# A change to a kernel

A Trainium2 kernel in raw Bass. Each change is traced through the code before it is run; then its result is given, and at the end why.

## The inputs

From the reference program:

~~~python
kernel_name = 'mk_adaln_ffn_d1_seqx_r2_bef02c'
_drawn_inputs = setup_inputs
def setup_inputs(seed: int=0):
    np.random.seed(seed)
    _w = jnp.asarray
    def _rec_inputs():
        import jax
        import jax.numpy as jnp
        _rk = jax.random.key(seed)
        x = -0.000125 + 0.9999 * jax.random.normal(jax.random.fold_in(_rk, 1), (8, 512, 2048), jnp.float32)
        _lenS = 512 - jax.random.randint(jax.random.fold_in(_rk, 7), (8,), 0, max(1, 512 // 4) + 1, jnp.int32)
        _lenS2 = 512 - jax.random.randint(jax.random.fold_in(_rk, 8), (8,), 0, max(1, 512 // 4) + 1, jnp.int32)
        itok_B_3_7 = jax.random.randint(jax.random.fold_in(_rk, 11), (8,), 3, 8, jnp.int32)
        return (x, itok_B_3_7)
    x, itok_B_3_7 = _rec_inputs()
    def _L0_cond_setup():
        import jax, jax.numpy as jnp
        import numpy as np
        RANK = 16
        ALPHA = 16.0
        SCALING = ALPHA / RANK
        N_ADAPTERS = 8
        IN_F = 2048
        OUT_F = 2048
        BATCH = 4
        SEQ = 1024
        key = jax.random.key(seed)
        kx, ka, kb, ki = jax.random.split(key, 4)
        x = jax.random.normal(kx, (BATCH, SEQ, IN_F), dtype=jnp.float32)
        A = jax.random.normal(ka, (N_ADAPTERS, OUT_F, RANK), dtype=jnp.float32) * 0.02
        B = jax.random.normal(kb, (N_ADAPTERS, RANK, IN_F), dtype=jnp.float32) * 0.02
        adapter_ids = jax.random.randint(ki, (BATCH,), 0, N_ADAPTERS, dtype=jnp.int32)
        return {'x': x, 'A': A, 'B': B, 'adapter_ids': adapter_ids}
    _L0_cond_all = _L0_cond_setup()
    _L0_cond_in = {k: v for k, v in _L0_cond_all.items() if k in ('A', 'B')}
    del _L0_cond_all
    def _L0_ffn_setup():
        import jax, jax.numpy as jnp
        import numpy as np
        TOP_K = 2
        SCALING = 32.0 / 64.0
        key = jax.random.key(seed)
        ks = jax.random.split(key, 6)
        Bsz, S, Din, Dout, R, E = (4, 1024, 2048, 2048, 64, 16)
        x = jax.random.normal(ks[0], (Bsz, S, Din), dtype=jnp.float32)
        base_w = jax.random.normal(ks[1], (Dout, Din), dtype=jnp.float32) * 0.02
        base_b = jax.random.normal(ks[2], (Dout,), dtype=jnp.float32) * 0.02
        A = jax.random.normal(ks[3], (R, Din), dtype=jnp.float32) * (1.0 / np.sqrt(Din))
        B = jax.random.normal(ks[4], (E, Dout, R), dtype=jnp.float32) * 0.02
        router_w = jax.random.normal(ks[5], (E, Din), dtype=jnp.float32) * 0.02
        return {'x': x, 'base_w': base_w, 'base_b': base_b, 'A': A, 'B': B, 'router_w': router_w}
    _L0_ffn_all = _L0_ffn_setup()
    _L0_ffn_in = {k: v for k, v in _L0_ffn_all.items() if k in ('base_w', 'base_b', 'A', 'B', 'router_w')}
    del _L0_ffn_all
    return {'x': x, 'itok_B_3_7': itok_B_3_7, 'L0_cond_A': _L0_cond_in['A'], 'L0_cond_B': _L0_cond_in['B'], 'L0_ffn_base_w': _L0_ffn_in['base_w'], 'L0_ffn_base_b': _L0_ffn_in['base_b'], 'L0_ffn_A': _L0_ffn_in['A'], 'L0_ffn_B': _L0_ffn_in['B'], 'L0_ffn_router_w': _L0_ffn_in['router_w']}
def setup_inputs(seed=0):
    import zlib
    import numpy as np
    out = dict(_drawn_inputs(seed))
    spreads = {}
    factors = {'L0_ffn_base_b': 2.768, 'L0_ffn_A': 8.0, 'L0_ffn_B': 8.0, 'L0_ffn_router_w': 8.0}
    for name, (base, spread) in spreads.items():
        noise = np.random.default_rng([zlib.crc32(name.encode()), seed]).standard_normal(out[name].shape)
        drawn = base * np.exp(spread * noise) if base else spread * noise
        out[name] = jnp.asarray(drawn.astype(out[name].dtype))
    for name, factor in factors.items():
        out[name] = (out[name] * factor).astype(out[name].dtype)
    return out
~~~

## The kernel

This version passes the check below. Parts that the changes do not touch are left out, as marked.

~~~python
from contextlib import ExitStack
import concourse.bass as bass
from concourse import mybir
F32 = mybir.dt.float32
F32R = mybir.dt.float32r
I32 = mybir.dt.int32
U32 = mybir.dt.uint32
ALU = mybir.AluOpType
ACT = mybir.ActivationFunctionType
AX = mybir.AxisListType
P = 128
BANK = 512
RING = 8
XRING = 8
def adaln_ffn(nc, x, itok, cond_A, cond_B, base_w, base_b, ffn_A, ffn_B, router_w, out):
    NB, T, D = x.shape
    NAD, _, RK = cond_A.shape
    E, O, R = ffn_B.shape
    NT = T // P
    NC = D // BANK
    KD = D // P
    KC = KD // NC
    OC = O // BANK
    EH = E // 2
    NP = E // 2
    MT = OC * NT
    assert T == BANK and NB * RK == P and NAD * RK == P and 2 * R == P and EH * RK == P and D == O
    W_GROUPS = O // (NT * P)
    PIECES = 2 * W_GROUPS
    NW = PIECES * KD
    TB_R, TB = 2 * RK, 3 * RK
    SQ = 32
    RS = (R + E + SQ - 1) // SQ
    NQ = P // SQ
    BK = 2 * RK
    ET = BANK // P
    EG = 4
    GROUPS = E // EG * OC
    PER_C = E // EG
    WB = 4
    WN = BANK // 2
# ... lines 42 to 50 left out
    with ExitStack() as ctx:
        def sb(name, shape, dt=F32):
            return ctx.enter_context(nc.sbuf_tensor(name, shape, dt))
        def sem(name):
            return ctx.enter_context(nc.semaphore(name))
        def f32(ap):
            return ap.bitcast(F32)
        g_dram = nc.dram_tensor("g_hilo", (2, P, O), F32, kind="Internal").ap()
# ... lines 59 to 62 left out
        with (nc.sbuf_tensor("early", [P, 2, RING, WN], F32) as early,
              nc.sbuf_tensor("early_u", [P, 2, 2, EG, ET * R], F32) as early_u):
# ... lines 65 to 71 left out
        xT = sb("xT", [P, XRING, T])
# ... lines 73 to 76 left out
        bxp = tmp[:, 0, :]
        bx = sb("bx", [P, T])
        ident = sb("ident", [P, P])
        spread = sb("spread", [P, 2, P], F32R)
# ... lines 81 to 87 left out
        ssum = sb("ssum", [P, NT])
        rs = sb("rs", [P, NT])
        top = sb("top", [P, NT, 8])
        xh = xT[:, :, :].rearrange("p a (h m) -> p (a h) m", h=2)
        sel = xT[:, 0, 0:NT * 2 * E].rearrange("p (t k e) -> p t k e", t=NT, k=2)
        comb = xT[:, 1, 0:NT * E].rearrange("p (t e) -> p t e", t=NT)
        wt2 = xT[:, 1, 128:128 + 2 * NT].rearrange("p (t k) -> p t k", t=NT)
        topf = xT[:, 1, 256:256 + 2 * NT].rearrange("p (t k) -> p t k", t=NT)
        topi = xT[:, 1, 384:384 + 8 * NT].bitcast(U32).rearrange("p (t k) -> p t k", t=NT)
        combk = xT[:, 2:4, :].rearrange("p a (t e k) -> p (a t) e k", e=E, k=RK)
        flat = bexpT[:, :, :, :].rearrange("p c a o -> p (c a o)")
        def carve(at, n):
            return flat[:, at:at + n]
        conda_q = carve(0, D).rearrange("p (n f) -> p n f", n=NAD)
# ... lines 102 to 111 left out
        BR = O // P
# ... lines 113 to 116 left out
        ps = ctx.enter_context(nc.psum_tensor("ps", [P, 8, BANK], F32))
        HB, ACC, MISC, BXB = 2, 4, 6, 7
# ... lines 119 to 135 left out
        s_xe, s_bxq = sem("x_transposed"), sem("bx_products")
        s_bxhi, s_bxlo = sem("bx_partial_hi"), sem("bx_partial_lo")
        s_bxp, s_lg, s_rep, s_bx = sem("bx_partial"), sem("logits"), sem("bx_spread"), sem("bx_copied")
        s_lm, s_exp, s_comb, s_ct = sem("logits_minus_max"), sem("exp"), sem("comb"), sem("comb_transposed")
# ... lines 140 to 145 left out
        DVE_PER_FRONT = 17
        def need(eng, s, v):
            if v > 0:
                eng.wait_ge(s, v)
        class Batch:
            def __init__(self, n):
                self.n, self.half, self.q = n, n // 2, n % 2
        def batches(step):
            for n in range(NB):
                step(Batch(n), Batch(n + 1) if n + 1 < NB else None)
        def is_last(f):
            return f.n + 1 >= NB
        X_AT = {82 + 3 * j // 2: j for j in range(KD)}
        BX_AFTER = {90: 4, 101: 8}
        SLOT_AT = {103: 8, 106: 9, 109: 10, 112: 11, 115: 12, 119: 13, 123: 14}
        SLOT_LAG = 4
        GA_AFTER, SEL_AFTER = 42, 62
        BT_AT, FA_AT, GA_AT, SEL_AT = 24, 36, 56, 72
        H_AFTER = 122
        E_AT = {30: 0, 50: 1, 62: 2, 74: 3, 82: 4, 88: 5, 92: 6, 99: 7, 107: 8, 116: 9}
        E_LATE = {0: 10, 1: 11, 2: 12, 3: 13, 5: 14, 6: 15}
        E_SLOT = (0, 1, 2, 4, 3, 0, 1, 2, 0, 1, 3, 4, 5, 6, 0, 1)
        E_LOAD_AT = {31: 3, 32: 4, 51: 5, 62: 6, 63: 7, 89: 8, 93: 9, 102: 10, 103: 11, 106: 12, 110: 13, 117: 14, 120: 15}
        PIECE_AT, X0_AT = {26: 5, 51: 6, 64: 7}, 32
        GLO_AT = 40
        XRES_AT, XQ_AT = {81: 0, 97: 1, 112: 2, 119: 3}, 108
        EB = 0
        WIDE_FROM = 2 * NT
        def e_bank(g):
            return EB if g >= len(E_AT) or g % 2 else HB
        def e_where(g):
            return g // PER_C, g % 2, g // 2 % 2
        def e_users(g):
            return [k for k in range(g) if E_SLOT[k] == E_SLOT[g]]
# ... lines 180 to 191 left out
        def load_small(eng, qs):
            for q in qs:
                eng.dma_start(ffna_q[q * SQ:(q + 1) * SQ, 0:R // SQ, :], ffna_v[q]).then_inc(s_small, 16)
                eng.dma_start(ffna_q[q * SQ:q * SQ + E, R // SQ, :], router_w[:, q * BANK:(q + 1) * BANK])\
                   .then_inc(s_small, 16)
        def load_cond_b(eng, qs):
            for q in qs:
                eng.dma_start(condb_q[q * SQ:(q + 1) * SQ], condb_v[q]).then_inc(s_condb, 16)
        T_FIRST = {m: (2 * m, 2 * m + 1) for m in range(8)}
        T_AHEAD = {12: (0,), 13: (1,), 14: (2,), 15: (3, 4)}
        T_AT = {0: (5, 6), 1: (7,), 4: (8, 9), 5: (10, 11), 6: (12, 13), 7: (14, 15)}
        REFILL_AT = {4: 0, 8: 1}
        def bx_before(m):
            return {4: range(0, KD), 8: range(KD, 2 * KD)}.get(m, ())
        def ring_place(f, j):
            return (j + KD // 2) % KD if f.n > 1 else j
        H_LO_AT = 1
        BXP_AT = 8
        SPREAD_AT, MAX_AT, EXP_AT, TOP_AT, COMB_AT, COMBK_AT = 9, 9, 9, 10, 11, 12
        REP_AT, CT_AT = 10, 13
        UP_AT = {13: 0, 14: 1}
        def load_xquad(eng, b, g, qs):
            for q in qs:
                eng.dma_start(xquad[q * SQ:(q + 1) * SQ, g], x_q[b, g, q]).then_inc(s_xquad[g], 16)
        def load_x0(eng, qs):
            for q in qs:
                eng.dma_start(xquad0[q * SQ:(q + 1) * SQ], x_0[q]).then_inc(s_x0[q // 2], 16)
        def load_w(eng, n, qs):
            need(eng, s_wt, (n - WB + 1) * KD)
            for q in qs:
                eng.dma_start(w_in[n % WB][q * SQ:(q + 1) * SQ], w_q[n, q]).then_inc(s_load[q // 2][n % WB], 16)
        def load_xres(eng, b, c):
            eng.dma_start(xres[:, :, c * BANK:(c + 1) * BANK],
                          x_v[b, :, :, c * BANK:(c + 1) * BANK]).then_inc(s_xres[c], 16)
        def load_first_xres(eng, k, h):
            eng.wait_ge(s_wt, (5 + k % 2) * KD)
            half = slice(h * (P // 2), (h + 1) * (P // 2))
            ts, cols = slice(k % 2 * 2, k % 2 * 2 + 2), slice(k // 2 * 2 * BANK, (k // 2 + 1) * 2 * BANK)
            eng.dma_start(xres[half, ts, cols], x_v[0, half, ts, cols]).then_inc(s_xres[k], 16)
        def xquad_free(eng, f, g):
            eng.wait_ge(s_xe, (2 * f.n + g + 1) * KD)
        def load_cond_a(eng, h):
            half = slice(h * (P // 2), (h + 1) * (P // 2))
            eng.dma_start(conda_q[half], condA_q[half]).then_inc(s_conda, 16)
        def tile_bank(n, m):
            return (ACC, ACC + 1)[m % 2] if n * MT + m < WIDE_FROM else (ACC, ACC + 1, EB, EB + 1)[m % 4]
        def adapter(eng, b):
            return eng.value_load(tok[0:1, b:b + 1], min_val=0, max_val=NAD - 1)
        block = ctx.enter_context(nc.Block())
        @block.sync
        def _(sp):
            def store_g(g):
                sp.wait_ge(s_glo, g + 1)
                sp.dma_start(g_dram[:, :, g * BANK:(g + 1) * BANK].rearrange("l p o -> p l o"),
                             g_out[g]).then_inc(s_gst[g], 16)
# ... lines 247 to 305 left out
            def step(b, f):
                for c in range(OC):
                    if f is None and c == OC - 1:
                        for t in range(NT):
                            sp.wait_ge(s_out, b.n * MT + NT * c + t + 1)
                            sp.dma_start(out_v[b.n, :, t, c * BANK:(c + 1) * BANK],
                                         xres[:, t, c * BANK:(c + 1) * BANK]).then_inc(s_store[c], 16)
                        continue
                    if f is not None and c < 2 and not is_last(f):
                        xquad_free(sp, f, c)
                        load_xquad(sp, f.n + 1, c, range(0, NQ // 2))
                    sp.wait_ge(s_out, b.n * MT + NT * (c + 1))
                    sp.dma_start(out_v[b.n, :, :, c * BANK:(c + 1) * BANK],
                                 xres[:, :, c * BANK:(c + 1) * BANK]).then_inc(s_store[c], 16)
                    if f is None:
                        continue
                    load_gm(f.n, c)
                    if c > 0:
                        reload(b, f, c - 1)
                if f is not None:
                    reload(b, f, OC - 1)
            def reload(b, f, c):
                sp.wait_ge(s_store[c], b.n * 16 + 16)
                load_xres(sp, f.n, c)
# ... lines 330 to 333 left out
        def _(pool):
            pool.memset(ffna_q[:, R // SQ, :], 0.0).then_inc(s_const, 1)
            pool.wait_ge(s_const, 1)
            pool.memset(ident[:, :], 0.0).then_inc(s_idn, 1)
            pool.wait_ge(s_idn, 1)
            pool.affine_select(out=ident[:, :], in_=ident[:, :], compare_op=ALU.not_equal, fill=1.0, base=0,
                               pattern=[[-1, P]], channel_multiplier=1).then_inc(s_idn, 1)
            fills = [(f32(gm_r[64:P, :]), 0.0), (table[:, :, :], 0.0), (f32(sbx_r[64:P, :, :]), 1.0)]
            pool.wait_ge(s_idn, 2)
            for n, (where, value) in enumerate(fills):
                pool.memset(where, value).then_inc(s_const, 1)
                pool.wait_ge(s_const, n + 2)
            pool.iota(iota_e[:, :], [[1, E]], base=0, channel_multiplier=0,
                      allow_small_or_imprecise_dtypes=True).then_inc(s_iota, 1)
            pool.wait_ge(s_iota, 1)
            pool.wait_ge(s_tok, 16)
            ids = [adapter(pool, b) for b in range(NB)]
            pool.wait_ge(s_bias, 16)
            pool.tensor_copy(bias_n[:, 1, :].bitcast(F32R), bias_n[:, 0, :]).then_inc(s_biashi, 1)
            pool.wait_ge(s_biashi, 1)
            pool.tensor_tensor(bias_n[:, 2, :].bitcast(F32R), bias_n[:, 0, :], bias_n[:, 1, :], ALU.subtract)\
                .then_inc(s_biaslo, 1)
            pool.wait_ge(s_bT, KC)
            pool.wait_ge(s_biaslo, 1)
            for b in range(NB):
                pool.tensor_copy(bT[:, :, b // 2, b % 2 * RK:(b % 2 + 1) * RK],
                                 bT_all[:, :, bass.ds(ids[b], 1), :].rearrange("p j n k -> p j (n k)"))\
                    .then_inc(s_bsel, 1)
            def front(f):
                pool.wait_ge(s_table, 4)
                need(pool, s_h, (f.n - 1) * 2 * OC)
                need(pool, s_lg, f.n - 1)
                pool.tensor_copy(cur[:, f.q, :], table[:, f.n, :]).then_inc(s_cur, 1)
                pool.wait_ge(s_cur, f.n + 1)
                pool.wait_ge(s_sbhi, f.n + 1)
                pool.tensor_tensor(sbx_r[32:64, f.q, :], bx[32:64, :], f32(sbx_r[32:64, f.q, :]), ALU.subtract)\
                    .then_inc(s_sblo, 1)
                pool.wait_ge(s_sblo, f.n + 1)
                if f.n == 0:
                    pool.wait_ge(s_ef, max(g for g in range(GROUPS) if E_SLOT[g] == 2) + 1)
                for h in range(2):
                    pool.wait_ge(s_uhi, f.n * 2 + h + 1)
                    pool.tensor_tensor(u_r[:, f.q, 1, h, :], tmp[:, h, :], f32(u_r[:, f.q, 0, h, :]),
                                       ALU.subtract).then_inc(s_ulo, 1)
            pool.wait_ge(s_biaslo, 1)
            front(Batch(0))
            def step(b, f):
                if f is not None:
                    front(f)
            batches(step)
        @block.scalar
        def _(act):
            def copy(dst, src):
                return act.activation(dst, src, ACT.Copy)
# ... lines 388 to 402 left out
            def copy_experts(g):
                act.wait_ge(s_ef, g + 1)
                for at, there, count in ((0, s_a, NB), (0, s_bT, KC), (1, s_fat, 2), (1, s_sm, 1),
                                         (2, s_xe, 2 * KD)):
                    if g == PER_C * at:
                        act.wait_ge(there, count)
                c, q, i = e_where(g)
                src = ps[:, e_bank(g):e_bank(g) + 2, :].rearrange("p b o -> p (b o)")\
                    .rearrange("p (a h m) -> p a m h", a=EG, h=2)
                dst = bexpT[q * R:(q + 1) * R, c, i * EG:(i + 1) * EG, :].rearrange("r a (m h l) -> r l a m h", h=2, l=2)
                for l in range(2):
                    ins = copy(dst[:, l], src[l * R:(l + 1) * R])
                ins.then_inc(s_ec, 1)
            def last_g_hi():
                g = W_GROUPS - 1
                act.wait_ge(s_wmm, NW)
                act.wait_ge(s_ulo, 2)
                copy(g_out[g][:, 0, :].bitcast(F32R), ps[:, ACC + g % 2, :]).then_inc(s_ghi, 1)
            def h_hi(b, c):
                for h in range(2):
                    act.wait_ge(s_h, (b.n * OC + c) * 2 + h + 1)
                    if h == 0:
                        need(act, s_acc, (b.n * OC + c - 1) * NT)
                    copy(h_r[:, c % 2, 0, h, :], ps[:, HB + h, :]).then_inc(s_hhi, 1)
            def slot(f, m, refill=True):
                if refill and m in REFILL_AT and not is_last(f):
                    xquad_free(act, f, REFILL_AT[m])
                    load_xquad(act, f.n + 1, REFILL_AT[m], range(NQ // 2, NQ))
                if m == BXP_AT:
                    act.wait_ge(s_bxq, (f.n + 1) * 2 * KD)
                    if f.n < 2:
                        act.wait_ge(s_gst[2 * f.n + 1], 16)
                    need(act, s_ulo, f.n * 2)
                    copy(bxp, ps[:, BXB, :]).then_inc(s_bxp, 1)
                    need(act, s_rep, f.n)
                    copy(bxs_r[:, 0, :], ps[:, BXB, :]).then_inc(s_bxhi, 1)
                if m == EXP_AT:
                    act.wait_ge(s_lm, f.n + 1)
                    act.activation(ex[:, :, :], ex[:, :, :], ACT.Exp).then_inc(s_exp, 1)
                if m == REP_AT:
                    act.wait_ge(s_rep, f.n + 1)
                    need(act, s_up, f.n * 2)
                    need(act, s_sblo, f.n)
                    copy(bx[:, :], ps[:, BXB, :]).then_inc(s_bx, 1)
                    act.wait_ge(s_bx, f.n + 1)
                    need(act, s_acc, (f.n - 1) * MT)
                    copy(sbx_r[0:64, f.q, :], bx[0:64, :]).then_inc(s_sbhi, 1)
                if m == COMBK_AT:
                    act.wait_ge(s_comb, f.n + 1)
                    for a in range(2):
                        copy(combk[:, 2 * a:2 * a + 2].rearrange("p t e k -> p (t e) k"),
                             comb[:, 2 * a:2 * a + 2].rearrange("p t e -> p (t e)").unsqueeze(2)
                             .to_broadcast([P, 2 * E, RK])).then_inc(s_combk, 1)
                if m in UP_AT:
                    h = UP_AT[m]
                    act.wait_ge(s_up, f.n * 2 + h + 1)
                    if f.n == 1:
                        act.wait_ge(s_ef, GROUPS)
                    copy(u_r[:, f.q, 0, h, :], tmp[:, h, :]).then_inc(s_uhi, 1)
            first = Batch(0)
            for n in range(NW):
# ... lines 464 to 474 left out
                if n in E_AT:
                    copy_experts(E_AT[n])
                if n in SLOT_AT:
                    if SLOT_AT[n] in UP_AT:
                        act.wait_ge(s_gst[2], 16)
                    slot(first, SLOT_AT[n], False)
            act.wait_ge(s_wmm, NW)
            h_hi(first, 0)
            last_g_hi()
            act.wait_ge(s_wt, NW)
            load_xquad(act, 1, 1, (2, 3))
            def step(b, f):
                for c in range(OC):
                    for t in range(NT):
                        if t == H_LO_AT:
                            if c < OC - 1:
                                h_hi(b, c + 1)
                            elif f is not None:
                                h_hi(f, 0)
                        if b.n == 0 and c * NT + t in E_LATE:
                            copy_experts(E_LATE[c * NT + t])
                        if f is not None:
                            slot(f, c * NT + t)
            batches(step)
        @block.vector
        def _(dve):
# ... lines 501 to 511 left out
            def take_a():
                dve.wait_ge(s_conda, 32)
                for b in range(NB):
                    dve.tensor_copy(a_t[:, :, b * RK:(b + 1) * RK],
                                    conda_q[:, bass.ds(ids[b], 1), :].rearrange("p n (r k) -> p (n r) k", k=RK))\
                       .then_inc(s_a, 1)
            def ffna_transposes():
                dve.wait_ge(s_small, 2 * NQ * 16)
                by_r = ffna_q.rearrange("p t (l r) -> p r t l", l=SQ)
                to_r = ffnaT.rearrange("p r (t l) -> p r t l", l=SQ)
                for h in range(2):
                    part = slice(h * KD // 2, (h + 1) * KD // 2)
                    dve.transpose(to_r[:, part], by_r[:, part]).then_inc(s_fat, 1)
# ... lines 525 to 534 left out
            def b_transposes():
                dve.wait_ge(s_condb, 16 * NQ)
                for i in range(KC):
                    dve.transpose(bT_all[:, 4 * i:4 * i + 4, :, :].rearrange("p j n k -> p j (n k)")
                                  .rearrange("p j (t l) -> p j t l", l=SQ),
                                  condb_q[:, :, i * P:(i + 1) * P].rearrange("p t (j l) -> p j t l", l=SQ))\
                       .then_inc(s_bT, 1)
# ... lines 542 to 557 left out
            def take_g(g):
                dve.wait_ge(s_wmm, (g + 1) * 2 * KD)
                if g >= 2:
                    dve.wait_ge(s_gst[g - 2], 16)
                dve.tensor_copy(g_out[g][:, 0, :].bitcast(F32R), ps[:, ACC + g % 2, :]).then_inc(s_ghi, 1)
                g_lo(g)
            def g_lo(g):
                dve.wait_ge(s_ghi, g + 1)
                dve.tensor_tensor(g_out[g][:, 1, :].bitcast(F32R), ps[:, ACC + g % 2, :], g_out[g][:, 0, :],
                                  ALU.subtract).then_inc(s_glo, 1)
            def h_lo(b, c):
                for h in range(2):
                    dve.wait_ge(s_hhi, (b.n * OC + c) * 2 + h + 1)
                    dve.tensor_tensor(h_r[:, c % 2, 1, h, :], ps[:, HB + h, :], f32(h_r[:, c % 2, 0, h, :]),
                                      ALU.subtract).then_inc(s_hlo, 1)
            def x_transpose(f, k):
                g, j = k // KD, k % KD
                place = ring_place(f, j)
                cols = slice(j * SQ, (j + 1) * SQ)
                if f.n == 0:
                    src = xquad0[:, g * KD // 2:(g + 1) * KD // 2, cols]
                    if k == 0:
                        for half in range(2):
                            dve.wait_ge(s_x0[half], NQ // 2 * 16)
                else:
                    src = xquad[:, g, :, cols]
                    if j == 0:
                        dve.wait_ge(s_xquad[g], f.n * NQ * 16)
                if g == 0 and place == 0:
                    need(dve, s_ct, f.n * 2)
                if f.n < 2 and g == 0 and j in (KD // 2, 3 * KD // 4):
                    dve.wait_ge(s_ef, [e for e in range(GROUPS) if E_SLOT[e] == j // 4 + 1][f.n] + 1)
                need(dve, s_bxq, f.n * 2 * KD + (0 if f.n == 2 and g == 0 else k - KD + 1))
                dve.transpose(xh[:, place, :].rearrange("p (t l) -> p t l", l=SQ), src).then_inc(s_xe, 1)
            def slot(f, m, x_too=True):
                base = f.n * DVE_PER_FRONT
                at = {MAX_AT: 0, TOP_AT: 1, COMB_AT: 10}.get(m, 0)
                count = [at]
                def link(ins):
                    count[0] += 1
                    return ins.then_inc(s_dve, 1)
                def after(n=None):
                    dve.wait_ge(s_dve, base + (count[0] if n is None else n))
                def wide(ap):
                    return ap.unsqueeze(2).to_broadcast([P, NT, E])
                for j in (T_FIRST if f.n == 1 else T_AT).get(m, ()) if x_too else ():
                    x_transpose(f, 2 * j)
                    x_transpose(f, 2 * j + 1)
                if m == MAX_AT:
                    dve.wait_ge(s_bxp, f.n + 1)
                    dve.wait_ge(s_bxhi, f.n + 1)
                    dve.tensor_tensor(bxs_r[:, 1, :], bxp, f32(bxs_r[:, 0, :]), ALU.subtract).then_inc(s_bxlo, 1)
                    dve.wait_ge(s_lg, f.n + 1)
                    lg = ps[:, MISC, 0:NT * E].rearrange("p (t e) -> p t e", t=NT)
                    link(dve.tensor_reduce(mx[:, :], lg, AX.X, ALU.max))
                    after()
                    dve.tensor_tensor(ex[:, :, :], lg, wide(mx[:, :]), ALU.subtract).then_inc(s_lm, 1)
                if m == TOP_AT:
                    dve.wait_ge(s_exp, f.n + 1)
                    link(dve.tensor_reduce(ssum[:, :], ex[:, :, :], AX.X, ALU.add))
                    after()
# ... lines 619 to 630 left out
                            link(ins)
                    link(dve.scalar_tensor_tensor(out=rs[:, :], in0=top[:, :, 0], scalar=1e-6, in1=top[:, :, 1],
                                                  op0=ALU.add, op1=ALU.add))
                if m == COMB_AT:
                    after()
                    link(dve.reciprocal(ssum[:, :], rs[:, :]))
                    link(dve.tensor_copy(topf[:, :, :], topi[:, :, 0:2]))
# ... lines 638 to 645 left out
                        link(dve.tensor_tensor(sel[:, :, k, :], sel[:, :, k, :], wide(wt2[:, :, k]), ALU.mult))
                    after()
                    dve.tensor_tensor(comb[:, :, :], sel[:, :, 0, :], sel[:, :, 1, :], ALU.add).then_inc(s_comb, 1)
                if m in UP_AT:
                    h = UP_AT[m]
                    dve.wait_ge(s_ct, f.n * 2 + h + 1)
                    dve.wait_ge(s_bx, f.n + 1)
                    need(dve, s_ulo, f.n * 2 - 2 + h + 1)
# ... lines 654 to 656 left out
            for n in range(NW):
# ... lines 658 to 674 left out
                if n >= GLO_AT and n % (2 * KD) == GLO_AT % (2 * KD):
                    take_g(n // (2 * KD) - 1)
                if n - SLOT_LAG in SLOT_AT:
                    slot(first, SLOT_AT[n - SLOT_LAG], False)
            h_lo(first, 0)
            g_lo(W_GROUPS - 1)
            def step(b, f):
                for c in range(OC):
                    for t in range(NT):
                        m = c * NT + t
                        if t == H_LO_AT:
                            if c < OC - 1:
                                h_lo(b, c + 1)
                            elif f is not None:
                                h_lo(f, 0)
                        if f is not None and m == MT - 1:
                            slot(f, m)
                        dve.wait_ge(s_acc, b.n * MT + m + 1)
                        if b.n == 0 and m % 2 == 0:
                            dve.wait_ge(s_xres[c // 2 * 2 + t // 2], 32)
                        elif t == 0:
                            dve.wait_ge(s_xres[c], b.n * 16 + 32)
                        xs = xres[:, t, c * BANK:(c + 1) * BANK]
                        dve.tensor_tensor(xs, ps[:, tile_bank(b.n, m), :], xs, ALU.add).then_inc(s_out, 1)
                        if f is not None and m < MT - 1:
                            slot(f, m)
                        if b.n + 2 < NB:
                            for j in T_AHEAD.get(m, ()):
                                x_transpose(Batch(b.n + 2), 2 * j)
                                x_transpose(Batch(b.n + 2), 2 * j + 1)
            batches(step)
        @block.tensor
        def _(pe):
            pe.wait_ge(s_idn, 2)
            def flip(bank, at, src, n=P):
                return pe.transpose(ps[:, bank, at:at + n], src, ident[0:n, 0:n])
            def w_product(n):
# ... lines 712 to 719 left out
            def expert_flips(g):
                pe.wait_ge(s_ein[E_SLOT[g]], 32 * (len(e_users(g)) + 1))
                need(pe, s_ec, g - 1 if g < len(E_AT) else g)
                for k in range(2 * EG):
                    ins = flip(e_bank(g) + k // 4, k % 4 * P, e_in[E_SLOT[g]][:, k // 2, k % 2 * P:(k % 2 + 1) * P])
                ins.then_inc(s_ef, 1)
            def ga_products():
                pe.wait_ge(s_fat, 2)
                for s in range(KD):
                    ins = pe.matmul(ps[0:R + E, MISC, 0:P], ffnaT[:, s, 0:R + E], a_t[:, s, :], start=(s == 0),
                                    stop=(s == KD - 1))
                ins.then_inc(s_sm, 1)
            def sel_products():
                pe.wait_ge(s_grs, 1)
                for b in range(NB):
                    ins = pe.matmul(ps[:, MISC, P + b * E:P + (b + 1) * E], grT[:, b].rearrange("e g k -> e (g k)"),
                                    ident[0:E, 0:E], start=True, stop=True)
                ins.then_inc(s_sel, 1)
            def h_products(b, c):
                pe.wait_ge(s_cur, b.n + 1)
                if b.n == 0:
                    pe.wait_ge(s_ec, max(PER_C * (c + 1), len(E_AT) - 1))
                for h in range(2):
                    need(pe, s_hlo, (b.n * OC + c - 1) * 2 + h + 1)
                    for j in range(4):
                        ins = pe.matmul(ps[32 * j:32 * j + 32, HB + h, :], cur[:, b.q, 0:2 * RK],
                                        bexpT[:, c, 4 * h + j, :], start=True, stop=True)
                    ins.then_inc(s_h, 1)
            def tile_products(b, c, t):
                m = c * NT + t
                acc = ps[:, tile_bank(b.n, m), :]
                if b.n == 0 and m == 0:
                    pe.wait_ge(s_biasrow, 32)
                if m == 0:
                    pe.wait_ge(s_ulo, b.n * 2 + 2)
                    pe.wait_ge(s_sblo, b.n + 1)
                if t == 0:
                    pe.wait_ge(s_gm[c], b.n * 64 + 64)
                    pe.wait_ge(s_hlo, (b.n * OC + c) * 2 + 2)
                if b.n == 0 and m == 1:
                    pe.wait_ge(s_glo, W_GROUPS)
                if b.n * MT + m < WIDE_FROM + 2:
                    need(pe, s_out, b.n * MT + m - 1)
                else:
                    pe.wait_ge(s_out, b.n * MT + m - 3)
                if b.n == 0 and m == WIDE_FROM + 2:
                    pe.wait_ge(s_ec, GROUPS)
                tok_t = slice(t * P, (t + 1) * P)
                for h in range(2):
                    hi, lo = h_r[:, c % 2, 0, h, :], h_r[:, c % 2, 1, h, :]
                    pe.matmul(acc, u_r[:, b.q, 0, h, tok_t], hi, start=(h == 0), stop=False)
                    pe.matmul(acc, u_r[:, b.q, 0, h, tok_t], lo, start=False, stop=False)
                    pe.matmul(acc, u_r[:, b.q, 1, h, tok_t], hi, start=False, stop=False)
                pe.matmul(acc, sbx_r[:, b.q, tok_t], gm_r[:, c * BANK:(c + 1) * BANK], start=False, stop=True)\
                  .then_inc(s_acc, 1)
            def bx_products(f, m):
                for k in bx_before(m):
                    g, j = k // KD, k % KD
                    if k == 0:
                        need(pe, s_up, f.n * 2)
                        pe.wait_ge(s_bsel, NB)
                    pe.wait_ge(s_xe, f.n * 2 * KD + k + 1)
                    at = j % NQ * SQ
                    pe.matmul(ps[at:at + BK, BXB, g * (T // 2):(g + 1) * (T // 2)], bT[:, j, f.half, :],
                              xh[:, ring_place(f, j), :], start=(j < NQ), stop=(j >= KD - NQ)).then_inc(s_bxq, 1)
            def slot(f, m):
                if m == SPREAD_AT:
                    pe.wait_ge(s_bxp, f.n + 1)
                    pe.wait_ge(s_cur, f.n + 1)
                    for t in range(NT):
                        ins = pe.matmul(ps[:, MISC, t * E:(t + 1) * E], bxp[:, t * P:(t + 1) * P],
                                        cur[:, f.q, TB_R:TB_R + E], start=True, stop=True)
                    ins.then_inc(s_lg, 1)
                if m == REP_AT:
                    pe.wait_ge(s_bxhi, f.n + 1)
                    pe.wait_ge(s_bxlo, f.n + 1)
                    pe.matmul(ps[:, BXB, :], spread[:, f.q, :], bxs_r[:, 0, :], start=True, stop=False)
                    pe.matmul(ps[:, BXB, :], spread[:, f.q, :], bxs_r[:, 1, :], start=False, stop=True)\
                      .then_inc(s_rep, 1)
                if m == CT_AT:
                    pe.wait_ge(s_combk, f.n * 2 + 2)
                    for h in range(2):
                        if h == 1:
                            pe.wait_ge(s_bx, f.n + 1)
                        for t in range(NT):
                            w = combk[:, t, h * EH:(h + 1) * EH, :].rearrange("p e k -> p (e k)")
                            ins = flip((MISC, BXB)[h], t * P, w)
                        ins.then_inc(s_ct, 1)
# ... lines 808 to 823 left out
            def step(b, f):
                for c in range(OC):
                    if c < OC - 1:
                        h_products(b, c + 1)
                    elif f is not None:
                        h_products(f, 0)
                    for t in range(NT):
                        if f is not None:
                            bx_products(f, c * NT + t)
                        tile_products(b, c, t)
                        if b.n == 0 and c * NT + t in E_LATE:
                            expert_flips(E_LATE[c * NT + t])
                        if f is not None:
                            slot(f, c * NT + t)
            batches(step)
_INS = ["x", "itok_B_3_7", "L0_cond_A", "L0_cond_B", "L0_ffn_base_w", "L0_ffn_base_b", "L0_ffn_A", "L0_ffn_B",
        "L0_ffn_router_w"]
def kernel(**inputs):
# ... lines 842 to 846 left out
    for name in _INS:
        a = np.ascontiguousarray(inputs[name])
        arrays[f"in_{name}"] = a
        args.append(nc.dram_tensor(f"in_{name}", a.shape, mybir.dt.from_np(a.dtype), kind="ExternalInput").ap())
    shape = inputs["x"].shape
    args.append(nc.dram_tensor("out_0", shape, F32, kind="ExternalOutput").ap())
# ... lines 853 to 856 left out
~~~

## The check

Each version is built for the chip and then run in the instruction-level simulator with its race detector on. The run must end, and the outputs must be finite and agree with the reference within bounds. A version can fail by a data race, a semaphore race, a deadlock, NaN or inf, wrong values, a read of memory that it has not written, or a refusal by the build. The simulator fills memory that was never written with NaN and refuses most reads of bytes that still belong to an earlier tile.

## Change 1, to the kernel above

~~~diff
--- before.py
+++ after.py
@@ -1,3 +1,4 @@
+from collections import namedtuple
 from contextlib import ExitStack
 import concourse.bass as bass
 from concourse import mybir
@@ -88,13 +89,14 @@
         ssum = sb("ssum", [P, NT])
         rs = sb("rs", [P, NT])
         top = sb("top", [P, NT, 8])
+        router = sb("router", [P, 4, T])
         xh = xT[:, :, :].rearrange("p a (h m) -> p (a h) m", h=2)
-        sel = xT[:, 0, 0:NT * 2 * E].rearrange("p (t k e) -> p t k e", t=NT, k=2)
-        comb = xT[:, 1, 0:NT * E].rearrange("p (t e) -> p t e", t=NT)
-        wt2 = xT[:, 1, 128:128 + 2 * NT].rearrange("p (t k) -> p t k", t=NT)
-        topf = xT[:, 1, 256:256 + 2 * NT].rearrange("p (t k) -> p t k", t=NT)
-        topi = xT[:, 1, 384:384 + 8 * NT].bitcast(U32).rearrange("p (t k) -> p t k", t=NT)
-        combk = xT[:, 2:4, :].rearrange("p a (t e k) -> p (a t) e k", e=E, k=RK)
+        sel = router[:, 0, 0:NT * 2 * E].rearrange("p (t k e) -> p t k e", t=NT, k=2)
+        comb = router[:, 1, 0:NT * E].rearrange("p (t e) -> p t e", t=NT)
+        wt2 = router[:, 1, 128:128 + 2 * NT].rearrange("p (t k) -> p t k", t=NT)
+        topf = router[:, 1, 256:256 + 2 * NT].rearrange("p (t k) -> p t k", t=NT)
+        topi = router[:, 1, 384:384 + 8 * NT].bitcast(U32).rearrange("p (t k) -> p t k", t=NT)
+        combk = router[:, 2:4, :].rearrange("p a (t e k) -> p (a t) e k", e=E, k=RK)
         flat = bexpT[:, :, :, :].rearrange("p c a o -> p (c a o)")
         def carve(at, n):
             return flat[:, at:at + n]
@@ -156,7 +158,7 @@
         def is_last(f):
             return f.n + 1 >= NB
         X_AT = {82 + 3 * j // 2: j for j in range(KD)}
-        BX_AFTER = {90: 4, 101: 8}
+        BX_AFTER = {90: (0, KD), 101: (KD, 2 * KD)}
         SLOT_AT = {103: 8, 106: 9, 109: 10, 112: 11, 115: 12, 119: 13, 123: 14}
         SLOT_LAG = 4
         GA_AFTER, SEL_AFTER = 42, 62
@@ -197,19 +199,44 @@
         def load_cond_b(eng, qs):
             for q in qs:
                 eng.dma_start(condb_q[q * SQ:(q + 1) * SQ], condb_v[q]).then_inc(s_condb, 16)
-        T_FIRST = {m: (2 * m, 2 * m + 1) for m in range(8)}
-        T_AHEAD = {12: (0,), 13: (1,), 14: (2,), 15: (3, 4)}
-        T_AT = {0: (5, 6), 1: (7,), 4: (8, 9), 5: (10, 11), 6: (12, 13), 7: (14, 15)}
-        REFILL_AT = {4: 0, 8: 1}
-        def bx_before(m):
-            return {4: range(0, KD), 8: range(KD, 2 * KD)}.get(m, ())
-        def ring_place(f, j):
-            return (j + KD // 2) % KD if f.n > 1 else j
+        LATE_AT = MT // 4
+        X_GROUPS = (11, 22)
+        def x_transposes(b, m):
+            if b == 0:
+                n, at = (1, 4 * m) if m < 8 else (2, 4 * (m - 10))
+                return [(n, at + i) for i in range(4) if 0 <= at < 2 * KD // n]
+            if b == 1 and m < 6:
+                return [(2, k) for k in range(KD + (0, 3, 6, 9, 12, 14)[m], KD + (3, 6, 9, 12, 14, 16)[m])]
+            if b == 1:
+                per, at = (2, 2 * (m - 6)) if m < 12 else (3, 12 + 3 * (m - 12))
+                return [(3, k) for k in range(at, at + per)]
+            if m < LATE_AT:
+                return [(b + 1, 2 * KD - 2 * LATE_AT + 2 * m + i) for i in range(2)]
+            return [(b + 2, 2 * (m - LATE_AT) + i) for i in range(2)]
+        def bx_groups(b, m):
+            a, e = X_GROUPS
+            if b == 0:
+                groups = {4: (1, (0, KD)), 8: (1, (KD, 2 * KD))}
+            elif b == 1:
+                groups = {0: (2, (0, KD)), 6: (2, (KD, 2 * KD)), 12: (3, (0, a))}
+            else:
+                groups = {0: (b + 1, (a, e)), 4: (b + 1, (e, 2 * KD)), 12: (b + 2, (0, a))}
+            return [groups[m]] if m in groups else []
+        def refills(b, m):
+            if b == 0:
+                return {4: [(2, 0)], 8: [(2, 1)]}.get(m, [])
+            if b == 1:
+                return {0: [(3, 0)], 8: [(3, 1)]}.get(m, [])
+            return {0: [(4, 0)] if b == 2 else [], 4: [(b + 2, 1)], 12: [(b + 3, 0)]}.get(m, [])
+        def present(wanted):
+            return [p for p in wanted if p[0] < NB]
         H_LO_AT = 1
-        BXP_AT = 8
-        SPREAD_AT, MAX_AT, EXP_AT, TOP_AT, COMB_AT, COMBK_AT = 9, 9, 9, 10, 11, 12
-        REP_AT, CT_AT = 10, 13
-        UP_AT = {13: 0, 14: 1}
+        Steps = namedtuple("Steps", "bxp bx_lo logits peak exp spread top comb comb_k flips u")
+        FIRST_STEPS = Steps(8, 9, 9, 9, 9, 10, 10, 11, 12, 13, {13: (0,), 14: (1,)})
+        SECOND_STEPS = Steps(6, 6, 7, 7, 7, 7, 8, 9, 10, 11, {11: (0, 1)})
+        LATER_STEPS = Steps(4, 5, 7, 7, 7, 7, 8, 9, 10, 11, {11: (0, 1)})
+        def steps_of(f):
+            return (FIRST_STEPS, FIRST_STEPS, SECOND_STEPS, LATER_STEPS)[min(f.n, 3)]
         def load_xquad(eng, b, g, qs):
             for q in qs:
                 eng.dma_start(xquad[q * SQ:(q + 1) * SQ, g], x_q[b, g, q]).then_inc(s_xquad[g], 16)
@@ -228,8 +255,8 @@
             half = slice(h * (P // 2), (h + 1) * (P // 2))
             ts, cols = slice(k % 2 * 2, k % 2 * 2 + 2), slice(k // 2 * 2 * BANK, (k // 2 + 1) * 2 * BANK)
             eng.dma_start(xres[half, ts, cols], x_v[0, half, ts, cols]).then_inc(s_xres[k], 16)
-        def xquad_free(eng, f, g):
-            eng.wait_ge(s_xe, (2 * f.n + g + 1) * KD)
+        def xquad_free(eng, n, g):
+            eng.wait_ge(s_xe, (2 * n - 1 + g) * KD)
         def load_cond_a(eng, h):
             half = slice(h * (P // 2), (h + 1) * (P // 2))
             eng.dma_start(conda_q[half], condA_q[half]).then_inc(s_conda, 16)
@@ -311,9 +338,9 @@
                             sp.dma_start(out_v[b.n, :, t, c * BANK:(c + 1) * BANK],
                                          xres[:, t, c * BANK:(c + 1) * BANK]).then_inc(s_store[c], 16)
                         continue
-                    if f is not None and c < 2 and not is_last(f):
-                        xquad_free(sp, f, c)
-                        load_xquad(sp, f.n + 1, c, range(0, NQ // 2))
+                    for n, g in present(refills(b.n, c * NT)):
+                        xquad_free(sp, n, g)
+                        load_xquad(sp, n, g, range(0, NQ // 2))
                     sp.wait_ge(s_out, b.n * MT + NT * (c + 1))
                     sp.dma_start(out_v[b.n, :, :, c * BANK:(c + 1) * BANK],
                                  xres[:, :, c * BANK:(c + 1) * BANK]).then_inc(s_store[c], 16)
@@ -424,11 +451,9 @@
                     if h == 0:
                         need(act, s_acc, (b.n * OC + c - 1) * NT)
                     copy(h_r[:, c % 2, 0, h, :], ps[:, HB + h, :]).then_inc(s_hhi, 1)
-            def slot(f, m, refill=True):
-                if refill and m in REFILL_AT and not is_last(f):
-                    xquad_free(act, f, REFILL_AT[m])
-                    load_xquad(act, f.n + 1, REFILL_AT[m], range(NQ // 2, NQ))
-                if m == BXP_AT:
+            def slot(f, m):
+                at = steps_of(f)
+                if m == at.bxp:
                     act.wait_ge(s_bxq, (f.n + 1) * 2 * KD)
                     if f.n < 2:
                         act.wait_ge(s_gst[2 * f.n + 1], 16)
@@ -436,10 +461,10 @@
                     copy(bxp, ps[:, BXB, :]).then_inc(s_bxp, 1)
                     need(act, s_rep, f.n)
                     copy(bxs_r[:, 0, :], ps[:, BXB, :]).then_inc(s_bxhi, 1)
-                if m == EXP_AT:
+                if m == at.exp:
                     act.wait_ge(s_lm, f.n + 1)
                     act.activation(ex[:, :, :], ex[:, :, :], ACT.Exp).then_inc(s_exp, 1)
-                if m == REP_AT:
+                if m == at.spread:
                     act.wait_ge(s_rep, f.n + 1)
                     need(act, s_up, f.n * 2)
                     need(act, s_sblo, f.n)
@@ -447,14 +472,13 @@
                     act.wait_ge(s_bx, f.n + 1)
                     need(act, s_acc, (f.n - 1) * MT)
                     copy(sbx_r[0:64, f.q, :], bx[0:64, :]).then_inc(s_sbhi, 1)
-                if m == COMBK_AT:
+                if m == at.comb_k:
                     act.wait_ge(s_comb, f.n + 1)
                     for a in range(2):
                         copy(combk[:, 2 * a:2 * a + 2].rearrange("p t e k -> p (t e) k"),
                              comb[:, 2 * a:2 * a + 2].rearrange("p t e -> p (t e)").unsqueeze(2)
                              .to_broadcast([P, 2 * E, RK])).then_inc(s_combk, 1)
-                if m in UP_AT:
-                    h = UP_AT[m]
+                for h in at.u.get(m, ()):
                     act.wait_ge(s_up, f.n * 2 + h + 1)
                     if f.n == 1:
                         act.wait_ge(s_ef, GROUPS)
@@ -475,9 +499,9 @@
                 if n in E_AT:
                     copy_experts(E_AT[n])
                 if n in SLOT_AT:
-                    if SLOT_AT[n] in UP_AT:
+                    if SLOT_AT[n] in FIRST_STEPS.u:
                         act.wait_ge(s_gst[2], 16)
-                    slot(first, SLOT_AT[n], False)
+                    slot(first, SLOT_AT[n])
             act.wait_ge(s_wmm, NW)
             h_hi(first, 0)
             last_g_hi()
@@ -493,6 +517,9 @@
                                 h_hi(f, 0)
                         if b.n == 0 and c * NT + t in E_LATE:
                             copy_experts(E_LATE[c * NT + t])
+                        for n, g in present(refills(b.n, c * NT + t)):
+                            xquad_free(act, n, g)
+                            load_xquad(act, n, g, range(NQ // 2, NQ))
                         if f is not None:
                             slot(f, c * NT + t)
             batches(step)
@@ -572,7 +599,6 @@
                                       ALU.subtract).then_inc(s_hlo, 1)
             def x_transpose(f, k):
                 g, j = k // KD, k % KD
-                place = ring_place(f, j)
                 cols = slice(j * SQ, (j + 1) * SQ)
                 if f.n == 0:
                     src = xquad0[:, g * KD // 2:(g + 1) * KD // 2, cols]
@@ -583,16 +609,14 @@
                     src = xquad[:, g, :, cols]
                     if j == 0:
                         dve.wait_ge(s_xquad[g], f.n * NQ * 16)
-                if g == 0 and place == 0:
-                    need(dve, s_ct, f.n * 2)
                 if f.n < 2 and g == 0 and j in (KD // 2, 3 * KD // 4):
                     dve.wait_ge(s_ef, [e for e in range(GROUPS) if E_SLOT[e] == j // 4 + 1][f.n] + 1)
-                need(dve, s_bxq, f.n * 2 * KD + (0 if f.n == 2 and g == 0 else k - KD + 1))
-                dve.transpose(xh[:, place, :].rearrange("p (t l) -> p t l", l=SQ), src).then_inc(s_xe, 1)
-            def slot(f, m, x_too=True):
+                need(dve, s_bxq, f.n * 2 * KD + k - KD + 1)
+                dve.transpose(xh[:, j, :].rearrange("p (t l) -> p t l", l=SQ), src).then_inc(s_xe, 1)
+            def slot(f, m):
                 base = f.n * DVE_PER_FRONT
-                at = {MAX_AT: 0, TOP_AT: 1, COMB_AT: 10}.get(m, 0)
-                count = [at]
+                at = steps_of(f)
+                count = [{at.top: 1, at.comb: 10}.get(m, 0)]
                 def link(ins):
                     count[0] += 1
                     return ins.then_inc(s_dve, 1)
@@ -600,19 +624,17 @@
                     dve.wait_ge(s_dve, base + (count[0] if n is None else n))
                 def wide(ap):
                     return ap.unsqueeze(2).to_broadcast([P, NT, E])
-                for j in (T_FIRST if f.n == 1 else T_AT).get(m, ()) if x_too else ():
-                    x_transpose(f, 2 * j)
-                    x_transpose(f, 2 * j + 1)
-                if m == MAX_AT:
+                if m == at.bx_lo:
                     dve.wait_ge(s_bxp, f.n + 1)
                     dve.wait_ge(s_bxhi, f.n + 1)
                     dve.tensor_tensor(bxs_r[:, 1, :], bxp, f32(bxs_r[:, 0, :]), ALU.subtract).then_inc(s_bxlo, 1)
+                if m == at.peak:
                     dve.wait_ge(s_lg, f.n + 1)
                     lg = ps[:, MISC, 0:NT * E].rearrange("p (t e) -> p t e", t=NT)
                     link(dve.tensor_reduce(mx[:, :], lg, AX.X, ALU.max))
                     after()
                     dve.tensor_tensor(ex[:, :, :], lg, wide(mx[:, :]), ALU.subtract).then_inc(s_lm, 1)
-                if m == TOP_AT:
+                if m == at.top:
                     dve.wait_ge(s_exp, f.n + 1)
                     link(dve.tensor_reduce(ssum[:, :], ex[:, :, :], AX.X, ALU.add))
                     after()
@@ -631,7 +653,7 @@
                             link(ins)
                     link(dve.scalar_tensor_tensor(out=rs[:, :], in0=top[:, :, 0], scalar=1e-6, in1=top[:, :, 1],
                                                   op0=ALU.add, op1=ALU.add))
-                if m == COMB_AT:
+                if m == at.comb:
                     after()
                     link(dve.reciprocal(ssum[:, :], rs[:, :]))
                     link(dve.tensor_copy(topf[:, :, :], topi[:, :, 0:2]))
@@ -646,8 +668,7 @@
                         link(dve.tensor_tensor(sel[:, :, k, :], sel[:, :, k, :], wide(wt2[:, :, k]), ALU.mult))
                     after()
                     dve.tensor_tensor(comb[:, :, :], sel[:, :, 0, :], sel[:, :, 1, :], ALU.add).then_inc(s_comb, 1)
-                if m in UP_AT:
-                    h = UP_AT[m]
+                for h in at.u.get(m, ()):
                     dve.wait_ge(s_ct, f.n * 2 + h + 1)
                     dve.wait_ge(s_bx, f.n + 1)
                     need(dve, s_ulo, f.n * 2 - 2 + h + 1)
@@ -675,7 +696,7 @@
                 if n >= GLO_AT and n % (2 * KD) == GLO_AT % (2 * KD):
                     take_g(n // (2 * KD) - 1)
                 if n - SLOT_LAG in SLOT_AT:
-                    slot(first, SLOT_AT[n - SLOT_LAG], False)
+                    slot(first, SLOT_AT[n - SLOT_LAG])
             h_lo(first, 0)
             g_lo(W_GROUPS - 1)
             def step(b, f):
@@ -687,8 +708,6 @@
                                 h_lo(b, c + 1)
                             elif f is not None:
                                 h_lo(f, 0)
-                        if f is not None and m == MT - 1:
-                            slot(f, m)
                         dve.wait_ge(s_acc, b.n * MT + m + 1)
                         if b.n == 0 and m % 2 == 0:
                             dve.wait_ge(s_xres[c // 2 * 2 + t // 2], 32)
@@ -696,12 +715,10 @@
                             dve.wait_ge(s_xres[c], b.n * 16 + 32)
                         xs = xres[:, t, c * BANK:(c + 1) * BANK]
                         dve.tensor_tensor(xs, ps[:, tile_bank(b.n, m), :], xs, ALU.add).then_inc(s_out, 1)
-                        if f is not None and m < MT - 1:
+                        if f is not None:
                             slot(f, m)
-                        if b.n + 2 < NB:
-                            for j in T_AHEAD.get(m, ()):
-                                x_transpose(Batch(b.n + 2), 2 * j)
-                                x_transpose(Batch(b.n + 2), 2 * j + 1)
+                        for n, k in present(x_transposes(b.n, m)):
+                            x_transpose(Batch(n), k)
             batches(step)
         @block.tensor
         def _(pe):
@@ -772,8 +789,8 @@
                     pe.matmul(acc, u_r[:, b.q, 1, h, tok_t], hi, start=False, stop=False)
                 pe.matmul(acc, sbx_r[:, b.q, tok_t], gm_r[:, c * BANK:(c + 1) * BANK], start=False, stop=True)\
                   .then_inc(s_acc, 1)
-            def bx_products(f, m):
-                for k in bx_before(m):
+            def bx_products(f, span):
+                for k in range(*span):
                     g, j = k // KD, k % KD
                     if k == 0:
                         need(pe, s_up, f.n * 2)
@@ -781,22 +798,23 @@
                     pe.wait_ge(s_xe, f.n * 2 * KD + k + 1)
                     at = j % NQ * SQ
                     pe.matmul(ps[at:at + BK, BXB, g * (T // 2):(g + 1) * (T // 2)], bT[:, j, f.half, :],
-                              xh[:, ring_place(f, j), :], start=(j < NQ), stop=(j >= KD - NQ)).then_inc(s_bxq, 1)
+                              xh[:, j, :], start=(j < NQ), stop=(j >= KD - NQ)).then_inc(s_bxq, 1)
             def slot(f, m):
-                if m == SPREAD_AT:
+                at = steps_of(f)
+                if m == at.logits:
                     pe.wait_ge(s_bxp, f.n + 1)
                     pe.wait_ge(s_cur, f.n + 1)
                     for t in range(NT):
                         ins = pe.matmul(ps[:, MISC, t * E:(t + 1) * E], bxp[:, t * P:(t + 1) * P],
                                         cur[:, f.q, TB_R:TB_R + E], start=True, stop=True)
                     ins.then_inc(s_lg, 1)
-                if m == REP_AT:
+                if m == at.spread:
                     pe.wait_ge(s_bxhi, f.n + 1)
                     pe.wait_ge(s_bxlo, f.n + 1)
                     pe.matmul(ps[:, BXB, :], spread[:, f.q, :], bxs_r[:, 0, :], start=True, stop=False)
                     pe.matmul(ps[:, BXB, :], spread[:, f.q, :], bxs_r[:, 1, :], start=False, stop=True)\
                       .then_inc(s_rep, 1)
-                if m == CT_AT:
+                if m == at.flips:
                     pe.wait_ge(s_combk, f.n * 2 + 2)
                     for h in range(2):
                         if h == 1:
@@ -828,8 +846,8 @@
                     elif f is not None:
                         h_products(f, 0)
                     for t in range(NT):
-                        if f is not None:
-                            bx_products(f, c * NT + t)
+                        for n, span in present(bx_groups(b.n, c * NT + t)):
+                            bx_products(Batch(n), span)
                         tile_products(b, c, t)
                         if b.n == 0 and c * NT + t in E_LATE:
                             expert_flips(E_LATE[c * NT + t])
~~~

### Trace

1. The diff, hunk by hunk.
   - The import adds `namedtuple`.
   - `router` is new, [P,4,T] fp32, 8 KiB per partition. `sel`, `comb`, `wt2`, `topf`, `topi` and `combk` move onto it from `xT`.
   - `BX_AFTER` now holds spans.
   - The schedule helpers become `x_transposes`, `bx_groups`, `refills`, `present` and `Steps`. `xquad_free` takes (n, g).
   - SP and ACT refill `xquad` from `refills`.
   - The ACT, DVE and PE slots use `steps_of(f)`.
   - `x_transpose` loses `ring_place` and its `s_ct` wait.
   - The DVE step transposes after its slot, and the slot that ran before `s_acc` at m = 15 goes.
   - PE `bx_products` takes a span.

2. Constants: NB=8, T=512, D=2048, KD=16, NT=4, OC=4, MT=16, LATE_AT=4. Each batch has 32 transposes and 32 products.

3. Does each transpose occur once, in order?
   - b=0: m 0–7 give batch 1 k=0..31; m 10–13 give batch 2 k=0..15. At m=8,9 `at` is −8,−4, and at m=14,15 it is 16,20, all filtered.
   - b=1: m 0–5 give batch 2 k=16..31 (3,3,3,3,2,2). m 6–11 give batch 3 k=0..11, and m 12–15 give 12..23.
   - b=2: m 0–3 give batch 3 k=24..31; m 4–15 give batch 4 k=0..23.
   - Later batches repeat b=2, and `present` drops n≥8. Batch 7 starts at b=5 and ends at b=6 m=3. The `s_xe` counts stay monotone.

4. Ring reuse in `xT`. The wait is `f.n * 2 * KD + k - KD + 1`. For batch 2, k=0 it is 49, which is batch 1's product k=16, the previous reader of place 0. For k=16 it is 65, batch 2's own k=0. Every place has its reader counted. The old rotation and `s_ct` wait guarded routing data inside `xT`, which has left it. Expert slots 3 and 4 in places 8–15 keep their `s_ef` wait for f.n<2. Batch 2's first transpose needs products PE issues at b=0 m=8, after `E_LATE`'s last flip at m=6; the Trainium skill's tensor engine page says matmuls complete in program order.

5. `xquad` reuse. Loading (n,g) needs batch n−1's half g read, which is `2*(n-1)*KD+(g+1)*KD`, equal to the new `(2*n-1+g)*KD`. (2,0) waits for 48, (3,1) for 96, (4,0) for 112, (5,0) for 144.
   - Refills are (2,0),(2,1) at b=0 m=4,8; (3,0),(3,1) at b=1 m=0,8; (4,0),(4,1),(5,0) at b=2; then (b+2,1),(b+3,0). Each appears once.
   - SP visits `c*NT` = 0,4,8,12, covering all the keys, and ACT takes the other quads.
   - `s_xquad[g]` gains 64 per batch, and the next load cannot issue until transposes that waited for the full count are done, so increments cannot mix.

6. Could these waits deadlock?
   - b=0 m=4: ACT wants `s_xe` 48, and DVE finishes batch 1 k=15 at m=3.
   - b=1 m=0: PE wants 80, reached at b=0 m=13. At m=6 it wants 96, reached at m=5. At m=12 the span (0,11) wants 107, and DVE has 108 after m=11.
   - b=2 m=0: span (11,22) wants 118, and b=1 ended at 120. At m=4 it wants 128, reached at m=3.
   - Opposite direction: batch 3 k=0 at b=1 m=6 wants `s_bxq` 81, which PE's m=6 products give before tile 6. At b=1 m=15, k=23 wants 104, and PE has 107. At b=2 m=7, k=6 wants 119, and m=4 gave 128. At m=12, k=16 wants 129, and m=12's span gives it.
   - (5,0) at b=2 m=12 wants 144, reached at m=11. Every wait points to an earlier position or to work before the shared tile.

7. Can splitting products spoil BXB?
   - Each half starts at j<4, one per quadrant, and the PSUM page says a first matmul clears bits for the bank by quadrant. Half 0 ends at k=15 before half 1 starts at k=16, so the clear loses no partial sum; cuts at 11 and 22 change no order.
   - Between b=1 m=12 and b=2 m=4, does another matmul write BXB? SECOND_STEPS' flips end at m=11, and LATER_STEPS' spread is at m=7. None does.
   - Batch f's k=0 waits `need(pe, s_up, f.n * 2)`; those DVE products follow `s_bx`, so the BXB readers are finished. That closes bank conflicts as well.

8. Earlier front steps. For f≥3, ACT's bxp at m=4 waits `s_bxq`, met by PE's m=4 products. DVE's bx_lo at m=5 precedes PE's m=7, where logits come first and then spread, waiting `s_bxlo`. DVE peak at m=7 waits `s_lg`; ACT exp waits `s_lm`, then its spread waits `s_rep`. Top 8, comb 9, comb_k 10 and flips 11 form a chain, with both u halves at 11 after both `s_ct` increments. SECOND_STEPS has bxp and bx_lo at 6, the same order.
   - `h_lo` at m=5 waits ACT's m=5 copy, whose preceding m=4 waits are met. At m=9 likewise.
   - `s_dve` starts remain 0, 1, 10 on distinct m.

9. Could front data be overwritten early? `bxp` in `tmp` waits `s_ulo` f.n*2, set by Pool after its reads for f−1. `bx` waits `s_up` and `s_sblo`. `u_r[:, f.q]` at m=11 follows ACT's m=7 wait on `s_acc` (f.n−1)*MT, so batch f−2's tiles are done. PE's logits write MISC after `s_bxp`, which follows `s_ulo`, `s_uhi` and `s_up`, hence the DVE reads of MISC.

10. `router` contents. `topi` fits at 384:416, `wt2` 128:136, `topf` 256:264, `comb` 0:64, `sel` 0:128, and `combk` fills 1024 values. Printed writers: `topf`, `sel` (in place) and `comb` by DVE before `s_comb`, `combk` by ACT before `s_combk`. The first writers of `topi`, `sel` and `wt2` are in the omitted part of `slot`; only the base tensor of these views changed. For reuse, DVE's u step for f−1 waited on `s_ct`, which lies after `s_combk`, so comb and combk have been read before the next writes.

11. Is there room? 8 KiB is added. Visible resident tensors (`bexpT` 64, `xres` 32, `xquad` 32, `xT`, `u_r`, `h_r` 16 each, `gm_r` 8, `bT` 8 and smaller ones) suggest roughly 210 KiB before and 218 after. The SBUF page gives 224 KiB active and about 208 with the usual scratch. The passing version thus already suggests a smaller reserve, but declarations are omitted and the total cannot be formed. This remains open.

12. Prologue and omitted code. FIRST_STEPS equals the old step positions, and `SLOT_AT` covers 8..14. `BX_AFTER` spans match `range(*span)`; the caller is in an omitted line.

13. No fault follows from the printed lines. The riskiest new access is the early transpose of later batches into `xT`, closed by `need(dve, s_bxq, f.n * 2 * KD + k - KD + 1)`. The main residual risk is a refusal for space. The forecast is a pass.

Verdict before the run: it passes the check (chance of passing: 82 in 100).

### Result

The version passed the check. It also gave the right result on a Trainium2 chip.

## Why change 1 passed

A near version deadlocked:

~~~text
DeadlockException: Deadlock detected!
simulate(): machine quiescent with 7 timeline(s) still parked — deadlock:
  Core 0: DVE waits for PE, PE waits for DVE.
  Core 0: DVE is stuck at I-1884 (EventSemaphore, just before kernel.py:712): tile_done (Sem183) is 12 and must be >= 13. PE I-3719 (Matmult, kernel.py:785) would add 1, but comes 16 instructions after I-3694, where PE is stuck; 115 more instructions would add to it.
  Core 0: PE is stuck at I-3694 (EventSemaphore, just before kernel.py:795): u_product (Sem175) is 2 and must be >= 4. DVE I-1903 (TensorTensor, kernel.py:670) would add 1, but comes 10 instructions after I-1884, where DVE is stuck; 13 more instructions would add to it.
[cut]
~~~

From that version to this one:

~~~diff
--- before.py
+++ after.py
@@ -200,29 +200,33 @@
             for q in qs:
                 eng.dma_start(condb_q[q * SQ:(q + 1) * SQ], condb_v[q]).then_inc(s_condb, 16)
-        AHEAD_AT, LATE_AT = 10, MT // 4
+        LATE_AT = MT // 4
         X_GROUPS = (11, 22)
-        FIRST_GROUPS = (8, 22)
         def x_transposes(b, m):
             if b == 0:
-                first = [(1, k) for k in range(4 * m, 4 * m + 4) if m < 8]
-                return first + [(2, k) for k in range(4 * (m - AHEAD_AT), 4 * (m - AHEAD_AT) + 4) if m >= AHEAD_AT]
+                n, at = (1, 4 * m) if m < 8 else (2, 4 * (m - 10))
+                return [(n, at + i) for i in range(4) if 0 <= at < 2 * KD // n]
+            if b == 1 and m < 6:
+                return [(2, k) for k in range(KD + (0, 3, 6, 9, 12, 14)[m], KD + (3, 6, 9, 12, 14, 16)[m])]
+            if b == 1:
+                per, at = (2, 2 * (m - 6)) if m < 12 else (3, 12 + 3 * (m - 12))
+                return [(3, k) for k in range(at, at + per)]
             if m < LATE_AT:
                 return [(b + 1, 2 * KD - 2 * LATE_AT + 2 * m + i) for i in range(2)]
             return [(b + 2, 2 * (m - LATE_AT) + i) for i in range(2)]
         def bx_groups(b, m):
-            if b == 0 and m in (4, 8):
-                return [(1, (0, KD) if m == 4 else (KD, 2 * KD))]
-            ahead, now = FIRST_GROUPS if b == 0 else X_GROUPS, FIRST_GROUPS if b == 1 else X_GROUPS
-            if m == 12:
-                return [(b + 2, (0, ahead[0]))]
-            if b > 0 and m == 0:
-                return [(b + 1, (now[0], now[1]))]
-            if b > 0 and m == 4:
-                return [(b + 1, (now[1], 2 * KD))]
-            return []
+            a, e = X_GROUPS
+            if b == 0:
+                groups = {4: (1, (0, KD)), 8: (1, (KD, 2 * KD))}
+            elif b == 1:
+                groups = {0: (2, (0, KD)), 6: (2, (KD, 2 * KD)), 12: (3, (0, a))}
+            else:
+                groups = {0: (b + 1, (a, e)), 4: (b + 1, (e, 2 * KD)), 12: (b + 2, (0, a))}
+            return [groups[m]] if m in groups else []
         def refills(b, m):
             if b == 0:
                 return {4: [(2, 0)], 8: [(2, 1)]}.get(m, [])
-            return {0: [(3, 0)] if b == 1 else [], 4: [(b + 2, 1)], 12: [(b + 3, 0)]}.get(m, [])
+            if b == 1:
+                return {0: [(3, 0)], 8: [(3, 1)]}.get(m, [])
+            return {0: [(4, 0)] if b == 2 else [], 4: [(b + 2, 1)], 12: [(b + 3, 0)]}.get(m, [])
         def present(wanted):
             return [p for p in wanted if p[0] < NB]
@@ -230,7 +234,8 @@
         Steps = namedtuple("Steps", "bxp bx_lo logits peak exp spread top comb comb_k flips u")
         FIRST_STEPS = Steps(8, 9, 9, 9, 9, 10, 10, 11, 12, 13, {13: (0,), 14: (1,)})
+        SECOND_STEPS = Steps(6, 6, 7, 7, 7, 7, 8, 9, 10, 11, {11: (0, 1)})
         LATER_STEPS = Steps(4, 5, 7, 7, 7, 7, 8, 9, 10, 11, {11: (0, 1)})
         def steps_of(f):
-            return FIRST_STEPS if f.n < 2 else LATER_STEPS
+            return (FIRST_STEPS, FIRST_STEPS, SECOND_STEPS, LATER_STEPS)[min(f.n, 3)]
         def load_xquad(eng, b, g, qs):
             for q in qs:
~~~

The easiest place to break is the first product of a batch being started too early. `bx_products` opens with `need(pe, s_up, f.n * 2)` because BXB still serves the batch before. This wait is in the code, and PE issues in order, so the `s_up` increments must come from DVE slots that need no later tile.

In the near version, `if m == 12:` also ran at b=0, so batch 2's products began before tile 12. They wait for `s_up` 4. Batch 1 follows `FIRST_STEPS`, whose u work is `{13: (0,), 14: (1,)}`. DVE reaches it only after `s_acc` 13, which tile 12 supplies. The message names this pair: PE I-3694 sees u_product at 2 and needs 4, while DVE I-1884 sees tile_done at 12 and needs 13.

Here the b=0 groups hold only m=4 and m=8. Batch 2 starts at `0: (2, (0, KD))` of b=1, after both u slots of batch 1. Batch 3 and later do start at m=12, but the batch before has u at `{11: (0, 1)}`, after tile 11. `SECOND_STEPS` also puts bxp at 6, where batch 2's second half is now issued.

The trace in hindsight. The forecast was right. The count of steps 3 to 6 and the order of step 8 carried it, and the recounted values (80, 96, 107, 118, 128, 144; 81, 104, 119, 129) agree with the code. The gap is in step 6: it tested `s_xe` and `s_bxq`, but never `s_up`, the semaphore that deadlocked the near version. Step 7 quoted that wait only for bank safety, and step 8 gave m=11 without joining it to the product start at m=12. Step 11's sum rested on omitted declarations; the pass settles that the space fits. Steps 10 and 12 left unseen lines open; this run met no fault there.

To carry over. When products of a later batch are moved ahead in an in-order matmul queue, check each wait at their head, including the buffer-release one such as `s_up`, against the tile after which the other engine makes that increment.
